# A change to a kernel

A Trainium2 kernel in Tile for eight cores. Each change is traced through the code before it is run; then its result is given, and at the end why.

## The inputs

From the reference program:

~~~python
kernel_name = 'mk_vit_tower_postln_d1_tok_img768_r4_ac5911'
~~~

The reference program's inputs, by name, type and shape, before any split over the cores:

~~~text
x: bfloat16 [32, 64, 64, 3]
L0_tok_W: bfloat16 [768, 192]
L0_tok_b: bfloat16 [192]
L0_tok_pos_emb: bfloat16 [16, 192]
L0_attn_Wq: bfloat16 [192, 192]
L0_attn_bq: bfloat16 [192]
L0_attn_Wk: bfloat16 [192, 192]
L0_attn_bk: bfloat16 [192]
L0_attn_Wv: bfloat16 [192, 192]
L0_attn_bv: bfloat16 [192]
L0_attn_Wout: bfloat16 [192, 192]
L0_attn_bout: bfloat16 [192]
L0_ffn_W1: bfloat16 [8, 192, 768]
L0_ffn_b1: bfloat16 [8, 768]
L0_ffn_W2: bfloat16 [8, 768, 192]
L0_ffn_b2: bfloat16 [8, 192]
L0_ffn_Wr: bfloat16 [192, 8]
L0_ffn_br: bfloat16 [8]
~~~

## The kernel

This version passes the check below.

~~~python
import numpy as np
import concourse.bass as bass
from concourse import mybir
BF = mybir.dt.bfloat16
F32 = mybir.dt.float32
AF = mybir.ActivationFunctionType
ALU = mybir.AluOpType
AX = mybir.AxisListType
ALLC = ("core_a", "core_b", "hbm")
GROUPS = [list(range(8))]
BANK = 2048
def input_shard_spec():
    return {
        "x": (None, ("core_a", "core_b"), "hbm", None),
        "L0_tok_pos_emb": (ALLC, None),
        "L0_ffn_W1": (ALLC, None, None),
        "L0_ffn_b1": (ALLC, None),
        "L0_ffn_W2": (ALLC, None, None),
    }
WARM = [18, 0, 9, 12, 0, 0, 3]
def _consts():
    c = np.zeros((128, 18), np.float32)
    p = np.arange(128)
    c[:, 0] = (p // 16) % 2 == 0
    c[:, 1] = (p // 16) % 2 == 1
    c[:, 2:18] = (p[:, None] % 16) == np.arange(16)[None, :]
    return c
def _bf16(v):
    bits = np.array([v], np.float32).view(np.uint32) & np.uint32(0xFFFF0000)
    return float(bits.view(np.float32)[0])
def kernel(tc, ins, outs):
    nc = tc.nc
    ET = mybir.EngineType
    consts = nc.inline_tensor(_consts(), name="consts")
    with tc.sbuf_pool(name="sb", bufs=1) as sb, tc.psum_pool(name="ps", bufs=1) as ps:
        with tc.manual_schedule(engines={ET.PE, ET.Activation, ET.DVE, ET.Pool}):
            _emit(tc, nc, ins, outs, consts, sb, ps)
def _emit(tc, nc, ins, outs, consts, sb, ps):
    def S(name, shape, dt=BF):
        return sb.tile(shape, dt, name=name)
    def P(name, shape, bank, dt=F32):
        return ps.tile(shape, dt, name=name, offset=bank * BANK)
    cst = S("cst", [128, 18], F32)
    ident = S("ident", [128, 128])
    X = S("X", [128, 4, 2, 48])
    Wtok = S("Wtok", [99, 4, 2, 192])
    xT = S("xT", [99, 2, 4, 64])
    Wnat = [S(f"Wnat{i}", [96, 2, 193 if i == 3 else 192]) for i in range(4)]
    WT = [S(f"WT{i}", [97, 2, 192]) for i in range(4)]
    Wr = S("Wr", [128, 2, 8])
    brr = S("brr", [64, 8])
    W1a = S("W1a", [128, 768])
    W1b = S("W1b", [128, 768])
    b1p = S("b1p", [128, 768])
    ones = S("ones", [128, 512])
    W2 = S("W2", [128, 6, 192])
    b2r = S("b2r", [128, 192])
    names = ["L0_attn_Wk", "L0_attn_Wq", "L0_attn_Wv", "L0_attn_Wout"]
    bnames = ["L0_attn_bk", "L0_attn_bq", "L0_attn_bv", "L0_attn_bout"]
    def ldW(i):
        nc.sync.dma_start(out=Wnat[i][:, :, 0:192], in_=ins[names[i]].rearrange("(t p) e -> p t e", p=96))
    nc.sync.dma_start(out=X[:].rearrange("p r w c -> p (r w c)"), in_=ins["x"].rearrange("i (g r) w c -> (i g) (r w c)", g=4))
    ldW(1)
    Wtd = ins["L0_tok_W"].rearrange("(g p r) e -> p g (r e)", g=4, r=2)
    for g in (0, 2):
        nc.sync.dma_start(out=Wtok[0:96, g : g + 2].rearrange("p g r e -> p g (r e)"), in_=Wtd[:, g : g + 2])
    ldW(0)
    ldW(2)
    nc.sync.dma_start(out=cst[:], in_=consts[:, :])
    nc.sync.dma_start(out=WT[0][96:97, 1, :], in_=ins[bnames[0]][:].unsqueeze(0))
    ldW(3)
    W1d = ins["L0_ffn_W1"][0]
    nc.sync.dma_start(out=W1a[:], in_=W1d[0:128, :])
    nc.sync.dma_start(out=W1b[0:64, :], in_=W1d[128:192, :])
    nc.sync.dma_start(out=W1b[64:128, :], in_=W1d[128:192, :])
    nc.sync.dma_start(out=W2[:], in_=ins["L0_ffn_W2"][0].rearrange("(p k) d -> p k d", k=6))
    C3 = S("C3", [96, 2, 192])
    nc.vector.memset(ident[:], 0.0)
    nc.vector.memset(xT[96:99, 1, 3, :], 1.0)
    nc.gpsimd.dma_start(out=Wtok[96:98, 3, 1, :], in_=ins["L0_tok_pos_emb"][:, :])
    nc.gpsimd.dma_start(out=Wtok[98:99, 3, 1, :], in_=ins["L0_tok_b"][:].unsqueeze(0))
    nc.gpsimd.affine_select(
        out=ident[:], in_=ident[:], compare_op=ALU.not_equal, fill=1.0, base=0, pattern=[[-1, 128]], channel_multiplier=1
    )
    nc.gpsimd.tensor_copy(
        xT[96:98, 1, 3, :].rearrange("p (w i) -> p w i", w=2), ident[96:98, 96:98].unsqueeze(2).to_broadcast([2, 2, 32])
    )
    for i in (1, 2):
        nc.gpsimd.dma_start(out=WT[i][96:97, 1, :], in_=ins[bnames[i]][:].unsqueeze(0))
    hT = S("hT", [97, 2, 64])
    attnT = S("attnT", [97, 2, 64])
    hsA = S("hsA", [128, 64])
    hsB = S("hsB", [128, 64])
    everyA = [S(f"everyA{h}", [128, 8, 32]) for h in range(2)]
    everyB = S("everyB", [128, 8, 64])
    Vx = S("Vx", [128, 6, 4, 17])
    Wx = S("Wx", [128, 480])
    econst = S("econst", [64, 8], F32)
    junk = S("junk", [128, 128])
    nc.vector.memset(junk[:], 0.0)
    dps = [P(f"dp{b}", [128, 128], b) for b in (3, 1, 0, 5)]
    def warm(n, w=0, cols=128):
        for _ in range(n):
            nc.tensor.matmul(dps[w][0:cols], junk[:, 0:cols], junk[:], start=True, stop=True)
    nc.vector.memset(hT[96:97, 1, :], 1.0)
    nc.vector.memset(attnT[96:97, 1, :], 1.0)
    nc.vector.memset(Vx[:], 0.0)
    for g in range(4):
        nc.vector.memset(Vx[32 * g : 32 * g + 32, :, g, 16], 1.0)
    nc.vector.memset(ones[:], 1.0)
    A = S("A", [128, 8, 16])
    nc.vector.memset(A[64:128], 0.0)
    nc.vector.memset(C3[:], -1.0 / 64)
    nc.gpsimd.affine_select(
        out=C3[:], in_=C3[:], compare_op=ALU.not_equal, fill=191.0 / 64, base=0, pattern=[[96, 2], [-1, 192]], channel_multiplier=1
    )
    nc.gpsimd.dma_start(
        out=Wnat[3][:, :, 192:193], in_=ins[bnames[3]].rearrange("(t p o) -> p t o", t=2, o=1), allow_slow_non_contiguous=True
    )
    nc.gpsimd.dma_start(out=b2r[:], in_=ins["L0_ffn_b2"][:, :].unsqueeze(1).to_broadcast([8, 16, 192]))
    maskS = cst[0:96, 0:2]
    maskD = cst[0:64, 2:18]
    nc.scalar.preload_act_table_set("exp_and_friends")
    nc.scalar.copy(b1p[:].rearrange("p (a b) -> p a b", a=6), junk[:].unsqueeze(1).to_broadcast([128, 6, 128]))
    nc.sync.dma_start(out=b1p[0:1, :], in_=ins["L0_ffn_b1"][:, :])
    nc.sync.dma_start(out=Wr[:, 0, :], in_=ins["L0_ffn_Wr"][0:128, :])
    nc.sync.dma_start(out=Wr[0:64, 1, :], in_=ins["L0_ffn_Wr"][128:192, :])
    nc.sync.dma_start(out=brr[:], in_=ins["L0_ffn_br"][:].unsqueeze(0).to_broadcast([64, 8]))
    warm(WARM[0])
    X2 = [S(f"X2{w}", [128, 192]) for w in range(2)]
    xps = [P(f"xps{r}", [96, 2, 128], r, BF) for r in range(2)]
    for w in range(2):
        nc.vector.tensor_copy(X2[w][:].rearrange("p (r c) -> p r c", r=4), X[:, :, w, :])
    for r in range(2):
        for w in range(2):
            for c in range(0, 96, 32):
                nc.tensor.transpose(xps[r][c : c + 32, w, :], X2[w][:, r + 2 * c : r + 2 * c + 63 : 2], ident[:])
    for g in (0, 2):
        for r in range(2):
            src = xps[r][:].rearrange("p w (i g) -> p g w i", g=4)[:, g : g + 2]
            dst = xT[0:96, r, g : g + 2].rearrange("p g (w i) -> p g w i", w=2)
            if r == 1:
                nc.scalar.copy(dst, src)
            else:
                nc.vector.tensor_copy(dst, src)
    epsc = S("epsc", [128, 2])
    nc.vector.memset(epsc[:], 0.0)
    for col, left in enumerate((np.sqrt(192 * 9e-5), np.sqrt(192 * 1e-5))):
        for row in (0, 32, 64):
            part = _bf16(left)
            nc.vector.memset(epsc[row : row + 1, col : col + 1], part)
            left -= part
    nc.vector.memset(Wx[:], 0.0)
    nc.vector.memset(econst[:], float(np.e))
    def wtrans(i, tiles, blocks=((0, 0), (0, 1), (1, 0), (1, 1))):
        for ti, to in blocks:
                for c in range(0, 96, 32):
                    nc.tensor.transpose(
                        tiles[ti][c : c + 32, to * 96 : to * 96 + 96],
                        Wnat[i][:, to, ti * 96 + c : ti * 96 + c + 32],
                        ident[0:96, 0:96],
                    )
    def kk(t):
        return 96 + t
    wq = P("wq", [96, 2, 192], 6, BF)
    wk = [P(f"wk{i}", [96, 192], 5 + i, BF) for i in range(2)]
    wv = P("wv", [96, 2, 192], 3, BF)
    wo = P("wo", [97, 2, 192], 4)
    wtrans(1, [wq[:, 0], wq[:, 1]])
    nc.scalar.copy(WT[1][0:96], wq[:])
    warm(WARM[1])
    hps = [P("hps0", [96, 64], 2), P("hps1", [96, 64], 7)]
    order = [(g, r) for gg in (0, 2) for r in (0, 1) for g in (gg, gg + 1)]
    def emb(t, i):
        g, r = order[i]
        n = 99 if i == 7 else 96
        for c in range(0, 96, 32):
            nc.tensor.matmul(
                hps[t][c : c + 32, :],
                Wtok[0:n, g, r, t * 96 + c : t * 96 + c + 32],
                xT[0:n, r, g, :],
                start=i == 0,
                stop=i == 7,
            )
    for i in (0, 2, 4):
        for t in range(2):
            emb(t, i)
            emb(t, i + 1)
    for i in (6, 7):
        for t in range(2):
            emb(t, i)
    nc.vector.tensor_copy(hT[0:96, 0, :], hps[0][:])
    nc.scalar.copy(hT[0:96, 1, :], hps[1][:])
    wtrans(0, wk)
    nc.scalar.copy(WT[0][0:96, 0], wk[0][:])
    nc.vector.tensor_copy(WT[0][0:96, 1], wk[1][:])
    kps = [P(f"kps{t}", [96, 64], (0, 2)[t]) for t in range(2)]
    qps = [P(f"qps{t}", [96, 64], (1, 4)[t]) for t in range(2)]
    qTm = [S(f"qTm{t}", [96, 2, 64]) for t in range(2)]
    kT = [S(f"kT{t}", [96, 64]) for t in range(2)]
    def proj(i, dst):
        for to in range(2):
            for t in range(2):
                for c in range(0, 96, 32):
                    nc.tensor.matmul(
                        dst[to][c : c + 32],
                        WT[i][0 : kk(t), t, to * 96 + c : to * 96 + c + 32],
                        hT[0 : kk(t), t, :],
                        start=t == 0,
                        stop=t == 1,
                    )
    proj(1, [qps[0][:], qps[1][:]])
    for t in range(2):
        nc.vector.tensor_tensor(
            out=qTm[t][:],
            in0=qps[t][:].unsqueeze(1).to_broadcast([96, 2, 64]),
            in1=maskS.unsqueeze(2).to_broadcast([96, 2, 64]),
            op=ALU.mult,
        )
    wtrans(2, [wv[:, 0], wv[:, 1]], ((0, 0),))
    proj(0, [kps[0][:], kps[1][:]])
    wtrans(2, [wv[:, 0], wv[:, 1]], ((0, 1), (1, 0), (1, 1)))
    for t in range(2):
        nc.scalar.copy(kT[t][:], kps[t][:])
    nc.vector.tensor_copy(WT[2][0:96], wv[:])
    def vproj():
        for hh in range(2):
            for t in range(2):
                nc.tensor.matmul(
                    vps[64 * hh : 64 * hh + 64, :],
                    hT[0 : kk(t), t, :],
                    WT[2][0 : kk(t), t, hh * 96 : hh * 96 + 96],
                    start=t == 0,
                    stop=t == 1,
                )
    vps = P("vps", [128, 96], 2)
    rps = P("rps", [64, 193], 3)
    sps = P("sps", [128, 3, 512], 5)
    for hh in range(2):
        for w in range(2):
            g = 2 * hh + w
            for j in range(3):
                for p in range(2):
                    nc.tensor.matmul(
                        sps[32 * g : 32 * g + 32, j, 32 * p : 32 * p + 32],
                        qTm[hh][32 * j : 32 * j + 32, p, 32 * w : 32 * w + 32],
                        kT[hh][32 * j : 32 * j + 32, 32 * w : 32 * w + 32],
                        start=True,
                        stop=True,
                    )
    vproj()
    for t in range(2):
        nc.tensor.matmul(rps[:, 0:192], hT[0:96, t, :], C3[:, t, :], start=t == 0, stop=False)
    nc.tensor.matmul(rps[:, 192:193], ones[:, 0:64], epsc[:, 0:1], start=False, stop=False)
    for ti in range(2):
        for to in range(2):
            nc.tensor.matmul(
                wo[:, ti, :], Wnat[3][:, to, ti * 96 : ti * 96 + 97], C3[:, to, :], start=to == 0, stop=to == 1
            )
    sview = sps[:, :, 0:64].rearrange("p j (s k) -> p s j k", s=2)
    smax = [S(f"smax{i}", [128, 3], F32) for i in range(2)]
    sd = [S(f"sd{i}", [128, 3, 32], F32) for i in range(2)]
    E = [S(f"E{i}", [128, 96]) for i in range(2)]
    PT = [S(f"PT{i}", [128, 96]) for i in range(2)]
    avp = [P(f"avp{i}", [96, 4, 17], i) for i in range(2)]
    rec = [S(f"rec{i}", [96, 4], F32) for i in range(2)]
    an = S("an", [96, 4, 2, 16])
    def vcopy(g):
        nc.scalar.copy(Vx[32 * g : 32 * g + 32, :, g, 0:16], vps[32 * g : 32 * g + 32, :].rearrange("p (h d) -> p h d", d=16))
    for i in range(2):
        nc.vector.tensor_reduce(out=smax[i][:], in_=sview[:, i], axis=AX.X, op=ALU.max)
    for i in range(2):
        nc.vector.tensor_tensor(
            out=sd[i][:], in0=sview[:, i], in1=smax[i][:].unsqueeze(2).to_broadcast([128, 3, 32]), op=ALU.subtract
        )
    for g in range(3):
        vcopy(g)
    for i in range(2):
        nc.scalar.activation(E[i][:], sd[i][:].rearrange("p j k -> p (j k)"), AF.Exp, scale=0.25)
    vcopy(3)
    nc.scalar.copy(WT[3][:], wo[:])
    nc.scalar.preload_act_table_set("sqrt_and_friends")
    warm(WARM[2], 1)
    for i in range(2):
        nc.vector.transpose(PT[i][:], E[i][:])
    for i in range(2):
        for j in range(3):
            nc.tensor.matmul(
                avp[i][32 * j : 32 * j + 32], PT[i][:, 32 * j : 32 * j + 32], Vx[:, 2 * j + i, :, :], start=True, stop=True
            )
    warm(WARM[3], 3)
    for i in range(2):
        nc.vector.reciprocal(rec[i][:], avp[i][:, :, 16])
    for i in range(2):
        nc.vector.tensor_tensor(
            out=an[:, :, i, :], in0=avp[i][:, :, 0:16], in1=rec[i][:].unsqueeze(2).to_broadcast([96, 4, 16]), op=ALU.mult
        )
    for t in range(2):
        nc.vector.transpose(attnT[0:96, t, :], an[:, 2 * t : 2 * t + 2].rearrange("p g s d -> p (g s d)"))
    for t in range(2):
        for c in (0, 32):
            nc.tensor.matmul(
                rps[c : c + 32, 0:192], attnT[0 : kk(t), t, c : c + 32], WT[3][0 : kk(t), t, :], start=False, stop=t == 1
            )
    fps = [P(f"fps{k}", [128, 512], (4, 5, 6, 7, 2, 3)[k]) for k in range(6)]
    b1v = b1p[:].rearrange("d (p k) -> d k p", k=6)
    def bias(k):
        nc.tensor.matmul(fps[k][:], b1v[:, k, :], ones[:], start=True, stop=False)
    for k in range(4):
        bias(k)
    warm(WARM[4], 3)
    def rstd_of(src, cent, nm):
        sq = S("sq" + nm, [64, 193])
        ss = S("ss" + nm, [64, 1], F32)
        std = S("std" + nm, [64, 1], F32)
        rstd = S("rstd" + nm, [64, 1], F32)
        nc.scalar.activation(sq[:], src, AF.Square, accum_out=ss[:])
        nc.scalar.activation(std[:], ss[:], AF.Sqrt, scale=1.0 / 192)
        nc.vector.tensor_copy(cent, src[:, 0:192])
        nc.vector.reciprocal(rstd[:], std[:])
        return rstd
    rc = S("rc", [64, 192])
    rstd = rstd_of(rps[:], rc[:], "a")
    dg = S("dg", [64, 64])
    nc.vector.tensor_scalar(out=dg[:], in0=ident[0:64, 0:64], scalar1=rstd[:], scalar2=None, op0=ALU.mult)
    tpA = P("tpA", [128, 64], 1)
    tpB = P("tpB", [128, 64], 0)
    nc.tensor.matmul(tpA[:], rc[:, 0:128], dg[:], start=True, stop=True)
    nc.tensor.matmul(tpB[0:64, :], rc[:, 128:192], dg[:], start=True, stop=True)
    nc.tensor.matmul(tpB[64:128, :], rc[:, 128:192], dg[:], start=True, stop=True)
    nc.scalar.copy(hsA[:], tpA[:])
    nc.vector.tensor_copy(hsB[:], tpB[:])
    nc.scalar.preload_act_table_set("gelu_apprx_tanh_and_others")
    with tc.collective(
        replica_groups=GROUPS, shared_outs=[everyA[0][:], everyA[1][:], everyB[:]], sems=3, stream="x"
    ) as cc:
        for i, (e, h) in enumerate(((everyA[0], hsA[:, 0:32]), (everyA[1], hsA[:, 32:64]), (everyB, hsB[:]))):
            inc = cc.remote_dma_broadcast_einops(e[:], h, remote_sem=cc.sems[i], repeat="R p f -> S p R f")
        for i, e in enumerate((everyA[0], everyA[1], everyB)):
            cc.wait_inc(cc.sems[i], inc, acquire=[e[:]])
    w2m = S("w2m", [128, 7], F32)
    W2c = S("W2c", [128, 6, 192])
    b2c = S("b2c", [128, 192])
    nc.vector.reduce_sum(w2m[:, 0:3], W2[:, 0:3], axis=AX.X)
    bias(4)
    bias(5)
    warm(WARM[5], 2)
    lps = P("lps", [64, 8], 1)
    nc.tensor.matmul(lps[:], hsA[:], Wr[:, 0, :], start=True, stop=False)
    nc.tensor.matmul(lps[:], hsB[0:64, :], Wr[0:64, 1, :], start=False, stop=True)
    warm(WARM[6], 2)
    lg = S("lg", [64, 8], F32)
    top = S("top", [64, 8], F32)
    ld = S("ld", [64, 8], F32)
    ee = S("ee", [64, 8], F32)
    esum = S("esum", [64, 1], F32)
    erec = S("erec", [64, 1], F32)
    gm = S("gm", [64, 8], F32)
    nc.vector.tensor_tensor(out=lg[:], in0=lps[:], in1=brr[:], op=ALU.add)
    nc.vector.max(top[:], lg[:])
    nc.vector.tensor_scalar(out=ld[:], in0=lg[:], scalar1=top[:, 0:1], scalar2=None, op0=ALU.subtract)
    nc.gpsimd.tensor_tensor(out=ee[:], in0=econst[:], in1=ld[:], op=ALU.pow)
    nc.vector.reduce_sum(w2m[:, 3:6], W2[:, 3:6], axis=AX.X)
    nc.vector.reduce_sum(w2m[:, 6:7], b2r[:], axis=AX.X)
    nc.vector.tensor_scalar(out=w2m[:], in0=w2m[:], scalar1=1.0 / 192, scalar2=None, op0=ALU.mult)
    for k in range(6):
        nc.vector.tensor_scalar(out=W2c[:, k, :], in0=W2[:, k, :], scalar1=w2m[:, k : k + 1], scalar2=None, op0=ALU.subtract)
    nc.vector.reduce_sum(esum[:], ee[:], axis=AX.X)
    nc.vector.reciprocal(erec[:], esum[:])
    nc.vector.scalar_tensor_tensor(out=gm[:], in0=lg[:], scalar=top[:, 1:2], in1=ee[:], op0=ALU.is_ge, op1=ALU.mult)
    nc.vector.scalar_tensor_tensor(
        out=A[0:64],
        in0=gm[:].unsqueeze(2).to_broadcast([64, 8, 16]),
        scalar=erec[:],
        in1=maskD.unsqueeze(1).to_broadcast([64, 8, 16]),
        op0=ALU.mult,
        op1=ALU.mult,
    )
    nc.vector.tensor_scalar(out=b2c[:], in0=b2r[:], scalar1=w2m[:, 6:7], scalar2=None, op0=ALU.subtract)
    Wf = S("Wf", [128, 64])
    dgp = S("dgp", [64, 64])
    nc.vector.tensor_copy(
        dgp[:].rearrange("p (h w a) -> p w h a", h=2, w=2), dg[:].rearrange("p (w h a) -> p w h a", w=2, h=2)
    )
    hid = S("hid", [128, 6, 512])
    pieces = ((0, 1), (2,), (3,))
    ysb = [S(f"ysb{i}", [128, len(p), 192]) for i, p in enumerate(pieces)]
    z = [S(f"z{i}", [128, len(p), 192]) for i, p in enumerate(pieces)]
    where = {m: (i, p.index(m)) for i, p in enumerate(pieces) for m in p}
    yps = [P(f"yps{m}", [128, 192], (0, 1, 4, 5)[m]) for m in range(4)]
    W1av = W1a[:].rearrange("d (p k) -> d k p", k=6)
    W1bv = W1b[:].rearrange("d (p k) -> d k p", k=6)
    def passA(k, h):
        nc.tensor.matmul(
            fps[k][:].rearrange("p (s w i) -> p s w i", s=8, w=2)[:, :, h, :], W1av[:, k, :], everyA[h][:], start=False, stop=k >= 2 and h == 1
        )
    def passB(pr):
        for i in range(2):
            h = slice(64 * i, 64 * i + 64)
            nc.tensor.matmul(fps[2 * pr + i][:], W1bv[h, 2 * pr + i, :], everyB[h], start=False, stop=pr == 0)
    def gelu(k):
        nc.scalar.activation(
            hid[:, k, :].rearrange("p (m s a) -> p s m a", m=4, s=8),
            fps[k][:].rearrange("p (s m a) -> p s m a", s=8, m=4),
            AF.Gelu_apprx_tanh,
        )
    def ffn2(k, ms=range(4)):
        for m in ms:
            nc.tensor.matmul(yps[m][:], hid[:, k, m * 128 : m * 128 + 128], W2c[:, k, :], start=k == 0, stop=k == 5)
    for h in range(2):
        for k in range(2):
            passA(k, h)
    passB(0)
    gelu(0)
    gelu(1)
    passB(1)
    passB(2)
    for k in (2, 3, 4):
        passA(k, 0)
        passA(k, 1)
        gelu(k)
    ffn2(0)
    passA(5, 0)
    passA(5, 1)
    gelu(5)
    ffn2(1)
    ffn2(2)
    wps2 = P("wps2", [128, 128], 6)
    nc.tensor.matmul(wps2[:, 0:64], A[:].rearrange("p r a -> p (r a)"), ident[:, 0:64], start=True, stop=True)
    nc.vector.tensor_copy(
        Wf[:].rearrange("p (h w a) -> p w h a", h=2, w=2), wps2[:, 0:64].rearrange("p (w h a) -> p w h a", w=2, h=2)
    )
    for lo, x, src in ((0, 240, wps2[:, 0:96]), (96, 48, wps2[:, 16:48])):
        nc.vector.tensor_copy(
            Wx[:, lo : lo + 2 * x].rearrange("p (m x) -> p m x", m=2)[:, :, 0:16],
            src.rearrange("p (m x) -> p m x", m=2)[:, :, 0:16],
        )
    for m in range(4):
        for k in (3, 4, 5):
            ffn2(k, [m])
        i, o = where[m]
        if m % 2 == 0:
            nc.vector.tensor_copy(ysb[i][:, o, :], yps[m][:])
        else:
            nc.scalar.copy(ysb[i][:, o, :], yps[m][:])
    nc.scalar.preload_act_table_set("sqrt_and_friends")
    cps = P("cps", [64, 193], 7)
    nc.tensor.matmul(cps[:, 0:192], dgp[:], rc[:], start=True, stop=False)
    nc.tensor.matmul(cps[:, 192:193], ones[:, 0:64], epsc[:, 1:2], start=False, stop=False)
    nc.tensor.matmul(cps[:, 0:192], Wf[:], b2c[:], start=False, stop=False)
    with tc.collective(replica_groups=GROUPS, shared_outs=[t[:] for t in z], sems=len(pieces), stream="x") as cc:
        for i in range(len(pieces)):
            inc = cc.remote_dma_broadcast_einops(
                z[i][:], ysb[i][:], remote_sem=cc.sems[i], rearrange="R (S a) m c -> S (R a) m c"
            )
        for i in range(len(pieces)):
            cc.wait_inc(cc.sems[i], inc, acquire=[z[i][:]])
    for m in range(4):
        i, o = where[m]
        nc.tensor.matmul(cps[:, 0:192], Wx[:, 64 * m : 64 * m + 64], z[i][:, o, :], start=False, stop=m == 3)
    cent = S("cent", [64, 192])
    rstd2 = rstd_of(cps[:], cent[:], "b")
    fin = S("fin", [64, 192])
    nc.vector.tensor_scalar(out=fin[:], in0=cent[:], scalar1=rstd2[:], scalar2=None, op0=ALU.mult)
    outr = [S(f"outr{h}", [16, 8, 2, 192]) for h in range(2)]
    with tc.collective(replica_groups=GROUPS, shared_outs=[outr[0][:], outr[1][:]], sems=2, stream="x") as cc:
        for h in range(2):
            inc = cc.remote_dma_broadcast_einops(
                outr[h][:], fin[32 * h : 32 * h + 32, :], remote_sem=cc.sems[h], repeat="R (w p) f -> S p R w f", sizes={"w": 2}
            )
        for h in range(2):
            cc.wait_inc(cc.sems[h], inc, acquire=[outr[h][:]])
    for h in range(2):
        nc.sync.dma_start(
            out=outs[0][16 * h : 16 * h + 16].rearrange("i n d -> i (n d)"), in_=outr[h][:].rearrange("p r w f -> p (r w f)")
        )
~~~

## The check

Each version is built for the chip and then run in the instruction-level simulator with its race detector on. The run must end, and the outputs must be finite and agree with the reference within bounds. A version can fail by a data race, a semaphore race, a deadlock, NaN or inf, wrong values, a read of memory that it has not written, or a refusal by the build. The simulator fills memory that was never written with NaN and refuses most reads of bytes that still belong to an earlier tile. Tile gives a tile its slot at its first write; tiles of one tag take their slots in the order in which the code first writes them, while other ready work may be reordered; a deadlock over slots is found when the kernel is built.

## Change 1, to the kernel above

~~~diff
--- before.py
+++ after.py
@@ -17,7 +17,7 @@
         "L0_ffn_b1": (ALLC, None),
         "L0_ffn_W2": (ALLC, None, None),
     }
-WARM = [18, 0, 9, 12, 0, 0, 3]
+WARM = [18, 0, 0, 0, 2, 0, 2]
 def _consts():
     c = np.zeros((128, 18), np.float32)
     p = np.arange(128)
@@ -51,6 +51,7 @@
     brr = S("brr", [64, 8])
     W1a = S("W1a", [128, 768])
     W1b = S("W1b", [128, 768])
+    b1c = S("b1c", [128, 6])
     b1p = S("b1p", [128, 768])
     ones = S("ones", [128, 512])
     W2 = S("W2", [128, 6, 192])
@@ -98,7 +99,7 @@
     econst = S("econst", [64, 8], F32)
     junk = S("junk", [128, 128])
     nc.vector.memset(junk[:], 0.0)
-    dps = [P(f"dp{b}", [128, 128], b) for b in (3, 1, 0, 5)]
+    dps = [P(f"dp{b}", [128, 128], b) for b in (3, 1, 0, 5, 2)]
     def warm(n, w=0, cols=128):
         for _ in range(n):
             nc.tensor.matmul(dps[w][0:cols], junk[:, 0:cols], junk[:], start=True, stop=True)
@@ -123,6 +124,7 @@
     nc.scalar.preload_act_table_set("exp_and_friends")
     nc.scalar.copy(b1p[:].rearrange("p (a b) -> p a b", a=6), junk[:].unsqueeze(1).to_broadcast([128, 6, 128]))
     nc.sync.dma_start(out=b1p[0:1, :], in_=ins["L0_ffn_b1"][:, :])
+    nc.sync.dma_start(out=b1c[:], in_=ins["L0_ffn_b1"].rearrange("o (p k) -> (o p) k", k=6))
     nc.sync.dma_start(out=Wr[:, 0, :], in_=ins["L0_ffn_Wr"][0:128, :])
     nc.sync.dma_start(out=Wr[0:64, 1, :], in_=ins["L0_ffn_Wr"][128:192, :])
     nc.sync.dma_start(out=brr[:], in_=ins["L0_ffn_br"][:].unsqueeze(0).to_broadcast([64, 8]))
@@ -302,13 +304,14 @@
             nc.tensor.matmul(
                 rps[c : c + 32, 0:192], attnT[0 : kk(t), t, c : c + 32], WT[3][0 : kk(t), t, :], start=False, stop=t == 1
             )
-    fps = [P(f"fps{k}", [128, 512], (4, 5, 6, 7, 2, 3)[k]) for k in range(6)]
+    fpp = [P(f"fpp{i}", [128, 2, 512], 4 + 2 * i) for i in range(2)]
+    fps = [fpp[k // 2][:, k % 2, :] for k in range(4)] + [P(f"fps{k}", [128, 512], k - 2)[:] for k in (4, 5)]
     b1v = b1p[:].rearrange("d (p k) -> d k p", k=6)
     def bias(k):
-        nc.tensor.matmul(fps[k][:], b1v[:, k, :], ones[:], start=True, stop=False)
-    for k in range(4):
-        bias(k)
-    warm(WARM[4], 3)
+        nc.tensor.matmul(fps[k], b1v[:, k, :], ones[:], start=True, stop=False)
+    bias(0)
+    bias(1)
+    warm(WARM[4], 4)
     def rstd_of(src, cent, nm):
         sq = S("sq" + nm, [64, 193])
         ss = S("ss" + nm, [64, 1], F32)
@@ -342,12 +345,11 @@
     W2c = S("W2c", [128, 6, 192])
     b2c = S("b2c", [128, 192])
     nc.vector.reduce_sum(w2m[:, 0:3], W2[:, 0:3], axis=AX.X)
-    bias(4)
-    bias(5)
-    warm(WARM[5], 2)
+    bias(2)
     lps = P("lps", [64, 8], 1)
     nc.tensor.matmul(lps[:], hsA[:], Wr[:, 0, :], start=True, stop=False)
     nc.tensor.matmul(lps[:], hsB[0:64, :], Wr[0:64, 1, :], start=False, stop=True)
+    bias(3)
     warm(WARM[6], 2)
     lg = S("lg", [64, 8], F32)
     top = S("top", [64, 8], F32)
@@ -390,20 +392,27 @@
     yps = [P(f"yps{m}", [128, 192], (0, 1, 4, 5)[m]) for m in range(4)]
     W1av = W1a[:].rearrange("d (p k) -> d k p", k=6)
     W1bv = W1b[:].rearrange("d (p k) -> d k p", k=6)
+    def tok(k):
+        return fps[k].rearrange("p (m s a) -> p s m a", m=4, s=8)
     def passA(k, h):
         nc.tensor.matmul(
-            fps[k][:].rearrange("p (s w i) -> p s w i", s=8, w=2)[:, :, h, :], W1av[:, k, :], everyA[h][:], start=False, stop=k >= 2 and h == 1
+            tok(k)[:, :, 2 * h : 2 * h + 2],
+            W1av[:, k, :],
+            everyA[h][:].rearrange("p s (m a) -> p s m a", m=2),
+            start=False,
+            stop=k >= 2 and h == 1,
         )
     def passB(pr):
         for i in range(2):
             h = slice(64 * i, 64 * i + 64)
-            nc.tensor.matmul(fps[2 * pr + i][:], W1bv[h, 2 * pr + i, :], everyB[h], start=False, stop=pr == 0)
+            nc.tensor.matmul(
+                tok(2 * pr + i), W1bv[h, 2 * pr + i, :], everyB[h].rearrange("p s (m a) -> p s m a", m=4), start=pr == 2, stop=pr == 0
+            )
     def gelu(k):
-        nc.scalar.activation(
-            hid[:, k, :].rearrange("p (m s a) -> p s m a", m=4, s=8),
-            fps[k][:].rearrange("p (s m a) -> p s m a", s=8, m=4),
-            AF.Gelu_apprx_tanh,
-        )
+        if k < 4:
+            nc.scalar.activation(hid[:, k : k + 2, :], fpp[k // 2][:], AF.Gelu_apprx_tanh)
+        else:
+            nc.scalar.activation(hid[:, k, :], fps[k], AF.Gelu_apprx_tanh, bias=b1c[:, k : k + 1])
     def ffn2(k, ms=range(4)):
         for m in ms:
             nc.tensor.matmul(yps[m][:], hid[:, k, m * 128 : m * 128 + 128], W2c[:, k, :], start=k == 0, stop=k == 5)
@@ -412,19 +421,18 @@
             passA(k, h)
     passB(0)
     gelu(0)
-    gelu(1)
     passB(1)
     passB(2)
-    for k in (2, 3, 4):
+    for k in (2, 3):
+        passA(k, 0)
+        passA(k, 1)
+    gelu(2)
+    for k in (4, 5):
         passA(k, 0)
         passA(k, 1)
         gelu(k)
     ffn2(0)
-    passA(5, 0)
-    passA(5, 1)
-    gelu(5)
     ffn2(1)
-    ffn2(2)
     wps2 = P("wps2", [128, 128], 6)
     nc.tensor.matmul(wps2[:, 0:64], A[:].rearrange("p r a -> p (r a)"), ident[:, 0:64], start=True, stop=True)
     nc.vector.tensor_copy(
@@ -435,9 +443,10 @@
             Wx[:, lo : lo + 2 * x].rearrange("p (m x) -> p m x", m=2)[:, :, 0:16],
             src.rearrange("p (m x) -> p m x", m=2)[:, :, 0:16],
         )
+    for k in (2, 3, 4):
+        ffn2(k)
     for m in range(4):
-        for k in (3, 4, 5):
-            ffn2(k, [m])
+        ffn2(5, [m])
         i, o = where[m]
         if m % 2 == 0:
             nc.vector.tensor_copy(ysb[i][:, o, :], yps[m][:])
~~~

### Trace

1. The diff, in its order.
- WARM: indices 2, 3, 4, 6 become 0, 0, 2, 2.
- `b1c` [128, 6] bf16 is a new SBUF tile.
- `dps` gains a fifth entry, `dp2`, in bank 2.
- A sync DMA fills `b1c` from `L0_ffn_b1`.
- `fps0..3` become halves of `fpp0` (banks 4, 5) and `fpp1` (banks 6, 7). `fps4`, `fps5` stay in banks 2, 3. All six are now APs.
- `bias(0)`, `bias(1)` stay in place; `bias(2)`, `bias(3)` move after the first collective; `bias(4)`, `bias(5)` go. `warm(WARM[4], 4)` now targets `dp2`.
- `tok(k)` views a bank as (m s a). `passA` and `passB` write through it; `passB(2)` has `start=True`.
- `gelu` covers two banks for k = 0, 2, and takes `bias=b1c` for k = 4, 5.
- The pass, gelu and ffn2 order changes.

2. Warm-up matmuls. `warm(WARM[2], 1)` and `warm(WARM[3], 3)` run zero trips, so `dp1` and `dp5` are never written and take no slot. No line reads a `dps` tile, so no consumer loses its data. `dp0` gets two writes at `warm(WARM[6], 2)`, after `tpB` was copied to `hsB` and before `yps0`. `dp2` gets two writes of [128, 128].

3. Does `dp2` overwrite live data in bank 2? The bank's users in order are `hps0`, `kps1`, `vps`, `dp2`, `fps4`. The last read of `vps` is `vcopy(3)` on ScalarE, written earlier in the program than `warm(WARM[4], 4)`. Tile makes the slot wait for that accessor. `fps4` first appears at `passB(2)`, much later. The names `dp3, dp1, dp0, dp5, dp2` do not repeat. Closed.

4. Bank map of the new pairs. `P(f"fpp{i}", [128, 2, 512], 4 + 2 * i)` is 4096 bytes per partition: banks 4-5 and 6-7, ending at 8 × 2048. `fpp0` is first written by `bias(0)`. Its space was held by `wo` (bank 4, last read by `nc.scalar.copy(WT[3][:], wo[:])`) and `sps` (banks 5-7, last read by the two `sd` subtractions). Both reads precede `bias(0)`. `fpp1` is first written by `bias(2)`, later still. `fps5` in bank 3 follows `rps`, whose last reads are the Square and the `cent` copy in `rstd_of`.

5. Successors of these banks. `yps2` and `yps3` (banks 4, 5) are first written in `ffn2(0)`, after `gelu(0)`, the last reader of `fpp0`. `wps2` (bank 6) and `cps` (bank 7) come after `gelu(2)`, the last reader of `fpp1`. Can the coarser tiles close a cycle? PE order is passA 0/1, passB(0), passB(1), passB(2), passA 2/3, 4, 5, ffn2(0), ffn2(1), wps2. ACT order is gelu(0), gelu(2), gelu(4), gelu(5). Of PE's work each gelu needs only what is written before it, and of the gelus `ffn2(0)` needs only `gelu(0)`. No cycle forms.

6. Bank collisions. While `gelu(0)` reads 4-5, PE may go on with `passB(1)` in 6-7 and `passB(2)` in 2-3. While `gelu(2)` reads 6-7, PE writes 2-3. While `gelu(4)` reads 2, PE writes 3, then 0, 1, 4, 5. All disjoint. In `passB`, the two row tiles (rows 0-63 and 64-127) write `fps[2*pr]` and `fps[2*pr+1]`, which are different banks even inside one `fpp` tile. This meets the Trainium skill's PSUM page, which forbids different row tiles of TensorE writing one bank together. The next write to the same bank is a 128-row `passA`, which shares rows with either half.

7. Accumulation flags. For k = 0, 1: `bias` starts over all 512 columns, passA adds twice, `passB(0)` has `stop=True`. For k = 2, 3: bias starts, `passB(1)` adds, passA h = 0 adds, passA h = 1 stops. For k = 4, 5: is anything left uninitialised without the bias matmul? `passB(2)` has `start=pr == 2`, true, and `tok(k)` spans 8 × 4 × 16 = 512 columns on 128 partitions, so the whole bank is overwritten and its bits are set. The two passA calls then cover 8 × 2 × 16 = 256 columns each: m in {0, 1} and {2, 3}. Nothing stale survives.

8. Column order. Formerly a column was s·64 + token, and gelu permuted it to m·128 + s·16 + a, with token = 16m + a. Now `tok` places (s, m, a) at m·128 + s·16 + a directly. For passA h = 1, token 32 + 16m' + a goes to m = 2 + m', matching `tok(k)[:, :, 2 * h : 2 * h + 2]`. `everyA[h]` split by m = 2 and `everyB[h]` by m = 4 give the same free shapes as the outputs: [8, 2, 16] and [8, 4, 16]. `hid[:, k, m*128 : m*128+128]` therefore holds the same tokens as before. Each moving operand and each output has a partition dim plus three free dims, within the 4-D pattern; each output stays in one bank.

9. Gelu over two banks. `hid[:, k : k + 2, :]` and `fpp[k // 2][:]` are both [128, 2, 512]; k = 0 and 2 fill hid 0-3, while k = 4 and 5 fill the rest. 1024 elements are below the 4K PSUM free limit, and the Trainium skill's advanced-details page allows one instruction to read several PSUM banks. No `gelu(1)` or `gelu(3)` is needed.

10. Where does the bias of k = 4, 5 come from? `W1av` uses hidden index p·6 + k. `ins["L0_ffn_b1"].rearrange("o (p k) -> (o p) k", k=6)` puts b1[6p + k] at `b1c[p, k]`, the same index. Its source is the [1, 768] row already copied to `b1p[0:1, :]`, also bf16, so the sync queue does no cast. The last dim is contiguous (6 elements) on both sides. The DMA fills all 128 partitions, and the gelu waits for it through Tile. The function has scale 1, so func(in + bias) equals the former result.

11. Is a bf16 `[128, 1]` bias legal on ScalarE? The Trainium skill's ScalarE pages take bias as a per-partition pointer from SBUF; they do not name its dtype. The operand starts at an even byte (2k), so it is element-aligned. This stays the least certain point, without a line that refutes it.

12. AP handling: `fps` entries for k < 4 are slices of `[:, k % 2, :]` and for k = 4, 5 end in `[:]`, so `fps[k].rearrange` and `nc.tensor.matmul(fps[k], ...)` both receive APs. No old `fps[k][:]` use of consequence remains.

13. ffn2: k = 0, 1, then wps2, then k = 2, 3, 4 for all m, then 5 per m. Every `yps[m]` gets six terms, start at 0 and stop at 5, before its copy. `yps` sits in banks 0, 1, 4, 5 and wps2 in 6, so no start clears another's bits. `yps1` in bank 1 follows `lps`, read by the `lg` add before. SBUF grows by a 12-byte tile.

14. Weighing. Layout, flags, bank turnover and engine order all close. The riskiest new access is the bf16 bias pointer in `gelu(4)`, whose bytes are written by the `b1c` DMA under the right index; the other bold one, `passB(2)` as opener, is closed by `start=pr == 2` over all 512 columns. The forecast is a pass, with a build refusal over the bias dtype as the residue.

Verdict before the run: it passes the check (chance of passing: 85 in 100).

### Result

The version passed the check.

## Why change 1 passed

A near version deadlocked:

~~~text
concourse.bass_interp.DeadlockException: Deadlock detected!
Tile tpB_471 (needed by I-473, InstMatmult from kernel.py::332) is waiting for a slot of tag 'offset=0 bytes=2048 bufs=1 align_bytes=32' of pool 'ps' (bufs=1); all of that tag's slots are held by dp0_162.
If the tiles on a line above must be live at the same time, raise bufs= for their tag or give some of them another tag.
If tiles on the same bytes must be live at the same time, give one of them other bytes, for example with offset= or a larger ring window.
Core 0, ins I-474, InstMatmult from kernel.py::333 deadlocked waiting for instruction I-473, InstMatmult from kernel.py::332 to start in instruction I-474
[cut]
~~~

From that version to this one:

~~~diff
--- before.py
+++ after.py
@@ -100,5 +100,5 @@
     junk = S("junk", [128, 128])
     nc.vector.memset(junk[:], 0.0)
-    dps = [P(f"dp{b}", [128, 128], b) for b in (3, 1, 0, 5)]
+    dps = [P(f"dp{b}", [128, 128], b) for b in (3, 1, 0, 5, 2)]
     def warm(n, w=0, cols=128):
         for _ in range(n):
@@ -312,5 +312,5 @@
     bias(0)
     bias(1)
-    warm(WARM[4], 2)
+    warm(WARM[4], 4)
     def rstd_of(src, cent, nm):
         sq = S("sq" + nm, [64, 193])
~~~

The near version broke at a warm-up tile; each of these tiles shares a PSUM bank with real data. A `dp` tile holds its bank from its first write to its last access, and PE keeps the written order under `tc.manual_schedule`.

In the near version `warm(WARM[4], 2)` wrote `dp0` in bank 0 before `tpB`, whose tile is also in bank 0. `warm(WARM[6], 2)` writes `dp0` again, after the `tpB` matmuls. So `dp0` could not be released until a PE instruction that stands behind them. The message says this: `tpB_471`, needed by I-473, waits for a slot "held by dp0_162", and I-474 waits for I-473. The release rule is Tile's, as the message shows it.

`warm(WARM[4], 4)` writes `dp2` in bank 2 instead. That burst is the whole life of `dp2`: after `vps`, last read by `vcopy(3)`, and before `fps4`, first written in `passB(2)`. `dp0` is now written only by `warm(WARM[6], 2)`, after `tpB` has been copied to `hsB` and before `yps0`. In the earlier passing kernel the only calls on `dp0`, `warm(WARM[5], 2)` and `warm(WARM[6], 2)`, both stood after the copy of `tpB`. Its `warm(WARM[4], 3)` named `dp5` and ran zero trips, so `dp5` had no second burst after `bias(1)` had opened `fps1` in bank 5.

The trace in hindsight. The forecast was right. Steps 2 and 3 decide it: they place both `dp0` writes after `tpB` and fit `dp2` between `vps` and `fps4`. They do not state the danger of one warm-up tile spanning another tile in its bank, and step 5 sought a cycle only among the FFN tiles.

Step 6 is false for `passB(0)`: "The next write to the same bank is a 128-row `passA`". Both `passA` calls for k = 0 and 1 come before it; the next writes to banks 4 and 5 are `yps2` and `yps3` in `ffn2(0)`, after `gelu(0)`. Its conclusion stands, as those are 128-row too.

The result settles step 11's doubt for the build and simulator: the bf16 bias was accepted. On a chip it is not run.

To carry over. When a warm-up burst is added or moved in a manually scheduled kernel, list every write of its PSUM tile and check that no other tile of the same bank is first written between the first and the last of them.
